# A change to a kernel

A Trainium2 kernel in raw Bass. Each change is traced through the code before it is run; then its result is given, and at the end why.

## The inputs

From the reference program:

~~~python
kernel_name = 'mk_adj_preln_d1_adj_128_a03a24'
_drawn_inputs = setup_inputs
def setup_inputs(seed: int = 0):
    np.random.seed(seed)
    _w = jnp.asarray
    def _rec_inputs():
        import jax
        import jax.numpy as jnp
        _gk = jax.random.key(seed)
        x = -0.000929 + 1 * jax.random.normal(jax.random.fold_in(_gk, 1), (8192, 128), jnp.float32)
        _a = jax.random.bernoulli(jax.random.fold_in(_gk, 2), 0.000976562, (8192, 8192))
        _a = jnp.logical_or(_a, jnp.eye(8192, dtype=bool))
        _af = _a.astype(jnp.float32)
        _af = _af * jax.random.uniform(jax.random.fold_in(_gk, 3), (8192, 8192), jnp.float32, 0.05, 1e+09)
        adj = _af
        return x, adj
    x, adj = _rec_inputs()
    def _L0_gnn_setup():
        import jax, jax.numpy as jnp
        import numpy as np
        N, F_IN, F_OUT, H = (8192, 128, 128, 4)
        NEG = -1000000000.0
        key = jax.random.key(seed)
        k1, k2, k3, k4, k5 = jax.random.split(key, 5)
        x = jax.random.normal(k1, (N, F_IN), dtype=jnp.float32)
        edge = jax.random.uniform(k2, (N, N)) < 0.05
        mask = jnp.where(edge, 0.0, NEG).astype(jnp.float32)
        def xavier(k, shape, fan_in, fan_out):
            lim = float(np.sqrt(6.0 / (fan_in + fan_out)))
            return jax.random.uniform(k, shape, minval=-lim, maxval=lim, dtype=jnp.float32)
        W = xavier(k3, (H, F_IN, F_OUT), F_IN, F_OUT)
        a_src = xavier(k4, (H, F_OUT), F_OUT, 1)
        a_tgt = xavier(k5, (H, F_OUT), F_OUT, 1)
        return {'x': x, 'mask': mask, 'W': W, 'a_src': a_src, 'a_tgt': a_tgt}
    _L0_gnn_all = _L0_gnn_setup()
    _L0_gnn_in = {k: v for k, v in _L0_gnn_all.items() if k in ('W', 'a_src', 'a_tgt', )}
    del _L0_gnn_all
    return {
        "x": x,
        "adj": adj,
        "L0_gnn_W": _L0_gnn_in["W"],
        "L0_gnn_a_src": _L0_gnn_in["a_src"],
        "L0_gnn_a_tgt": _L0_gnn_in["a_tgt"],
    }
def setup_inputs(seed=0):
    import zlib
    import numpy as np
    out = dict(_drawn_inputs(seed))
    spreads = {}
    factors = {}
    for name, (base, spread) in spreads.items():
        noise = np.random.default_rng([zlib.crc32(name.encode()), seed]).standard_normal(out[name].shape)
        drawn = base * np.exp(spread * noise) if base else spread * noise
        out[name] = jnp.asarray(drawn.astype(out[name].dtype))
    for name, factor in factors.items():
        out[name] = (out[name] * factor).astype(out[name].dtype)
    return out
~~~

## The kernel

This version passes the check below. Parts that the changes do not touch are left out, as marked.

~~~python
from contextlib import ExitStack
import concourse.bass as bass
from concourse import mybir
P = 128
F32 = mybir.dt.float32
F16 = mybir.dt.float16
FP8 = mybir.dt.float8e5
I32 = mybir.dt.int32
U32 = mybir.dt.uint32
ALU = mybir.AluOpType
ACT = mybir.ActivationFunctionType
AX = mybir.AxisListType
EPS = 1e-5
SLOPE = 0.2
KAPPA = 2.0 ** -5
GAP = 16.5 / KAPPA
UNDERFLOW = 105.0
ROUNDING = 2.0 ** -22
HSCALE = 2.0 ** 12
class Arena:
    def __init__(self, tensor, start=0):
        self.tensor, self.at = tensor, start
    def take(self, dims, dt=F32, size=4):
        count = 1
        for d in dims:
            count *= d
        words = count * size // 4
        assert self.at + words <= self.tensor.shape[1], (self.at, words)
        v = self.tensor[:, self.at:self.at + words]
        self.at += words
        if dt != F32:
            v = v.bitcast(dt)
        names = "abcd"[:len(dims)]
        if len(dims) > 1:
            v = v.rearrange("p (" + " ".join(names) + ") -> p " + " ".join(names),
                            **{n: d for n, d in zip(names, dims)})
        return v
def gat_kernel(nc, x, adj, W, a_src, a_tgt, out):
    N, F = x.shape
    H, _, O = W.shape
    NT = N // P
    CH = 8
    NC = NT // CH
    assert F == P and O == P and H * O == 512 and NT % (2 * CH) == 0
    with ExitStack() as ctx:
        def sb(name, shape, dt=F32):
            return ctx.enter_context(nc.sbuf_tensor(name, shape, dt))
        c = dict(N=N, F=F, H=H, O=O, NT=NT, CH=CH, NC=NC)
        c["w_sb"] = sb("w_sb", [P, H, O])
        c["wst"] = sb("wst", [P, 2 * H])
        c["ident"] = sb("ident", [P, P])
        c["ones"] = sb("ones", [P, P])
# ... lines 53 to 56 left out
        c["arena"] = sb("arena", [P, 52150])
# ... lines 58 to 60 left out
        c["psum"] = [ctx.enter_context(nc.psum_tensor(f"ps{b}", [P, 1024], F32)) for b in range(4)]
        peaked_path(nc, ctx, c, W, a_src, a_tgt)
        dense_path(nc, ctx, c)
def peaked_path(nc, ctx, c, W, a_src, a_tgt):
    N, F, H, O, NT = (c[k] for k in ("N", "F", "H", "O", "NT"))
    w_sb, wst, ident, ones, mean, rstd, nmr, flag = (
        c[k] for k in ("w_sb", "wst", "ident", "ones", "mean", "rstd", "nmr", "flag"))
    x_t, out_t, adj_t = (c[k] for k in ("x_t", "out_t", "adj_t"))
    NP = 4
    PT = NT // NP
    G = 8
    RT = NT // G
    RC = RT * P
    NS = 4
    def sem(name):
        return ctx.enter_context(nc.semaphore(name))
    sums = nc.dram_tensor("sums", [N + P, F], F32).ap()
    sums_t = sums.rearrange("(t p) f -> p t f", p=P)
    A = Arena(c["arena"])
    h = A.take([NT, F])
    S0 = A.at
    strips = A.take([NS, NT, P])
    rowmax = A.take([RT, P])
    place = A.take([RC])
    range_at = A.take([G])
    dummy = A.take([1])
    earlier = A.take([P])
    cert = A.take([2, G + 1])
    hist = A.take([NT, G + 1])
    cmx = A.take([2])
    in_range = A.take([2])
    base = A.take([2])
    junk8 = A.take([2, G])
    junk = A.take([P])
    idx = A.take([2])
# ... lines 96 to 101 left out
    bad = A.take([4])
    tot = A.take([NT])
    wsq = A.take([2 * H])
    flag_f = A.take([1])
    a_bc = A.take([2, H, O])
    a_w = A.take([2, H, O])
    stats = A.take([NT, 6])
    half = A.take([NT])
    var = A.take([NT])
    D = Arena(c["arena"], S0)
    BT = 4
    agg = D.take([NT, F])
    stage = D.take([2, RC])
    x_rows = D.take([2, RT, F])
    v = D.take([2, BT, H, O])
    e = D.take([2, H, O])
    s2 = D.take([2, BT, 2, O])
    s1 = D.take([2, BT, O])
    osb = D.take([2, RT, O])
    assert D.at <= S0 + NS * NT * P
    turned_ps = [c["psum"][b][:, :].rearrange("p (t i) -> p t i", i=P) for b in range(2)]
    cells_ps = c["psum"][2]
    idx_ps = c["psum"][3][:, 0:P]
    sum_ps = c["psum"][3][:, 512:512 + F]
    proj_ps = [c["psum"][b // 2][:, (b % 2) * 512:(b % 2 + 1) * 512] for b in range(4)]
    agg_ps = [c["psum"][2 + b] for b in range(2)]
    s_w = sem("weights_landed")
    s_x = [sem(f"x{i}_landed") for i in range(NP)]
    s_ones = sem("ones_set")
    s_ident = sem("ident_set")
    s_zero = sem("zero_set")
    s_const = sem("constants_set")
    s_cleared = sem("sums_cleared")
    s_set = sem("setup_vector")
    s_sqrt = sem("setup_sqrt")
    s_stat = sem("layernorm_statistics")
    f_in = [sem(f"strip_piece{i}_landed") for i in range(NS * NP)]
    f_turn = sem("range_turned")
    f_exp = sem("range_exped")
    f_kept = sem("cert_kept")
    f_h = sem("h_tile")
    f_max = sem("strip_max")
    f_mt = sem("maxima_turned")
    f_mx = sem("column_max")
    f_nb = sem("bias_ready")
    f_up = sem("place_in_range")
    f_base = sem("range_found")
    f_idx = sem("row_found")
    f_idt = sem("rows_found_turned")
    f_same = sem("same_rows_found")
    f_dup = sem("duplicates_counted")
    f_target = sem("target_rows")
    f_sum = sem("same_rows_summed")
    f_rows = sem("summands_ready")
# ... lines 156 to 161 left out
    t_p = sem("tail_projected")
    t_v = sem("tail_v")
    t_e = sem("tail_exp")
    t_u = sem("tail_exp_below_one")
    t_m = sem("tail_elu")
    t_s2 = sem("tail_two_heads")
    t_s1 = sem("tail_head_sum")
    t_o = sem("tail_rows")
    t_out = [sem(f"tail_stored{b}") for b in range(2)]
    g_d = sem("check_vector")
    g_n = sem("check_norms")
    g_b = sem("check_turned")
    def strips_of(engine, body):
        for u in range(NS):
            body(u, u, u > 0, True)
        with engine.Fori(1, NT // NS - 1) as g:
            for u in range(NS):
                body(g * NS + u, u, True, True)
        for u in range(NS):
            body(NT - NS + u, u, True, u < NS - 1)
    def added_before(engine, s):
        if not isinstance(s, int) or s > 0:
            engine.wait_ge(f_added, s * 16)
    def tail_of(engine, body):
        with engine.Fori(0, G // 2 - 1) as kk:
            body(kk, True)
        body(G // 2 - 1, False)
    def landed(s, u):
        return (s - u) * (16 // NS) + 16
    NB = 2 * RT // BT
    CHECKS = 18
    with nc.Block() as block:
        @block.sync
        def _(sp):
            sp.sem_inc(f_turn, NS * G)
            def strip(s, u):
                for i in range(NP):
                    sp.wait_ge(f_turn, s * G + (i + 1) * (G // NP))
                    sp.dma_start(strips[:, u, i * PT:(i + 1) * PT, :],
                                 adj_t[:, i * PT:(i + 1) * PT, bass.ds(s * P, P)]).then_inc(f_in[u * NP + i], 16)
            strip(0, 0)
            sp.dma_start(w_sb[:, :, :], W.rearrange("h f o -> f h o")).then_inc(s_w, 16)
            sp.dma_start(a_bc[:, 0], a_src.partition_broadcast(P)).then_inc(s_w, 16)
            sp.dma_start(a_bc[:, 1], a_tgt.partition_broadcast(P)).then_inc(s_w, 16)
            for i in range(NP):
                sp.dma_start(h[:, i * PT:(i + 1) * PT, :], x_t[:, i * PT:(i + 1) * PT, :]).then_inc(s_x[i], 16)
            strip(1, 1)
            sp.wait_ge(s_zero, 1)
            sp.dma_start(sums_t, zero.unsqueeze(1).to_broadcast([P, NT + 1, F])).then_inc(s_cleared, 16)
            for u in range(2, NS):
                strip(u, u)
            with sp.Fori(1, NT // NS) as g:
                for u in range(NS):
                    strip(g * NS + u, u)
            sp.wait_ge(f_turn, (NT + NS) * G)
            for q in range(2):
                sp.dma_start(x_rows[:, q], x_t[:, q * RT:(q + 1) * RT, :]).then_inc(t_x[q], 16)
            sp.wait_ge(f_added, NT * 16)
            for k in range(G):
                sp.dma_start(agg[:, k * RT:(k + 1) * RT, :], sums_t[:, k * RT:(k + 1) * RT, :]).then_inc(t_agg[k], 16)
            def tail(kk, more):
                for q in range(2):
                    sp.wait_ge(t_o, (kk * 2 + q + 1) * (RT // BT))
                    if more:
                        sp.dma_start(x_rows[:, q], x_t[:, bass.ds((kk * 2 + q + 2) * RT, RT), :]).then_inc(t_x[q], 16)
                    sp.dma_start(out_t[:, bass.ds((kk * 2 + q) * RT, RT), :], osb[:, q]).then_inc(t_out[q], 16)
            tail_of(sp, tail)
            for q in range(2):
                sp.wait_ge(t_out[q], 16 * (G // 2 + 1))
        @block.gpsimd
        def _(pool):
            pool.memset(zero, 0.0).then_inc(s_zero, 1)
            pool.memset(ones[:, :], 1.0).then_inc(s_ones, 1)
            pool.wait_ge(s_ones, 1)
            pool.affine_select(ident[:, :], ones[:, :], pattern=[[-1, P]], compare_op=ALU.is_equal,
                               fill=0.0, base=0, channel_multiplier=1).then_inc(s_ident, 1)
            pool.iota(place, [[1, RC]], 0, 0, allow_small_or_imprecise_dtypes=True)
            pool.iota(range_at, [[RC, G]], 0, 0, allow_small_or_imprecise_dtypes=True)
            pool.iota(dummy, [[0, 1]], N, 1, allow_small_or_imprecise_dtypes=True)
            pool.iota(junk, [[0, P]], N, 1, allow_small_or_imprecise_dtypes=True).then_inc(s_const, 1)
            pool.wait_ge(s_const, 1)
            pool.affine_select(earlier, junk, pattern=[[-1, P]], compare_op=ALU.is_gt,
                               fill=0.0, base=0, channel_multiplier=1).then_inc(s_const, 1)
            pool.sem_inc(f_kept, 2)
            pool.sem_inc(t_s1, 2)
            pool.sem_inc(t_out[0], 16)
            pool.sem_inc(t_out[1], 16)
            def former(s, q):
                pool.wait_ge(f_exp, s * G + 2)
                pool.tensor_copy(hist[:, bass.ds(s - 1, 1), :], cert[:, q, :].unsqueeze(1)).then_inc(f_kept, 1)
                pool.wait_ge(f_rows, s + 1)
                pool.wait_ge(f_target, s + 1)
                added_before(pool, s - 1)
                pool.sem_inc(w_pool, 1)
                pool.indirect_dma_start(sums, bass.IndirectOffsetOnAxis(target[:, q, :], 0), rows[:, q, :], None,
                                        compute_op=ALU.add).then_inc(f_added, 16)
            def strip(s, u, has_former, has_next):
                if has_former:
                    former(s, (u + 1) % 2)
            pool.wait_ge(s_cleared, 16)
            strips_of(pool, strip)
            former(NT, 1)
            def tail(kk, more):
                for b in range(NB):
                    n = kk * NB + b
                    pool.wait_ge(t_m, (n + 1) * BT + 2)
                    pool.wait_ge(t_s1, n + 1)
                    pool.tensor_tensor(s2[:, b % 2], v[:, b % 2, :, 0:2, :], v[:, b % 2, :, 2:4, :], ALU.add).then_inc(t_s2, 1)
                    pool.wait_ge(t_s2, n + 3)
                    pool.tensor_tensor(s1[:, b % 2], s2[:, b % 2, :, 0, :], s2[:, b % 2, :, 1, :], ALU.add).then_inc(t_s1, 1)
            tail_of(pool, tail)
        @block.tensor
        def _(pe):
            def turn_maxima(s):
                pe.wait_ge(f_max, s + 1)
                pe.wait_ge(f_up, s + 1)
                for u in range(RT):
                    mm = pe.transpose(cells_ps[:, u * P:(u + 1) * P], rowmax[:, u, :], ident[:, :])
                mm.then_inc(f_mt, 1)
            def turn_idx(s, q):
                pe.wait_ge(f_idx, s)
                pe.transpose(idx_ps, idx[:, q:q + 1].to_broadcast([P, P]), ident[:, :]).then_inc(f_idt, 1)
            def sum_same(s):
                pe.wait_ge(f_same, s)
                pe.wait_ge(f_h, s)
                pe.wait_ge(f_rows, s)
                pe.matmul(sum_ps, same, h[:, bass.ds(s - 1, 1), :].rearrange("p t f -> p (t f)"),
                          start=True, stop=True).then_inc(f_sum, 1)
            def strip(s, u, has_former, has_next):
                for r in range(G):
                    pe.wait_ge(f_exp, s * G + r + 1)
                    if r % (G // NP) == 0:
                        pe.wait_ge(f_in[u * NP + r // (G // NP)], landed(s, u))
                    for m in range(RT):
                        mm = pe.transpose(turned_ps[r % 2][:, m, :], strips[:, u, r * RT + m, :], ident[:, :])
                    mm.then_inc(f_turn, 1)
                    if has_former and r == 5:
                        turn_idx(s, (u + 1) % 2)
                if has_next:
                    turn_maxima(s + 1)
                if has_former:
                    sum_same(s)
            def turn_sums(k):
                pe.wait_ge(t_agg[k], 16)
                for m in range(RT):
                    mm = pe.transpose(agg_ps[k % 2][:, m * P:(m + 1) * P], agg[:, k * RT + m, :], ident[:, :])
                mm.then_inc(t_turn, 1)
            def tail(k):
                pe.wait_ge(t_stage, k + 1)
                for m in range(RT):
                    pe.wait_ge(t_v, k * RT + m + 1)
                    pe.matmul(proj_ps[m % 4], stage[:, k % 2, m * P:(m + 1) * P],
                              w_sb[:, :, :].rearrange("f h o -> f (h o)"), start=True, stop=True).then_inc(t_p, 1)
                if k + 2 < G:
                    turn_sums(k + 2)
            pe.sem_inc(f_sum, 1)
            pe.wait_ge(s_ident, 1)
            turn_maxima(0)
            strips_of(pe, strip)
            turn_idx(NT, 1)
            sum_same(NT)
            pe.wait_ge(f_exp, NT * G + 2)
            pe.wait_ge(g_d, 1)
            pe.matmul(proj_ps[3][:, 0:2 * H], ones[:, :], wsq[:, :], start=True, stop=True).then_inc(g_n, 1)
            pe.wait_ge(g_d, CHECKS - 2)
            pe.transpose(proj_ps[2][0:1, 0:P], bad[:, 0:1], ident[:, :]).then_inc(g_b, 1)
            pe.wait_ge(f_rows, NT + 1)
            turn_sums(0)
            turn_sums(1)
            pe.wait_ge(g_d, CHECKS)
            for k in range(G):
                tail(k)
        @block.scalar
        def _(act):
            def h_tile(s):
                tile = h[:, bass.ds(s, 1), :].rearrange("p t f -> p (t f)")
                act.activation(tile, tile, ACT.Relu, scale=rstd[:, bass.ds(s, 1)],
                               bias=nmr[:, bass.ds(s, 1)]).then_inc(f_h, 1)
            def strip(s, u, has_former, has_next):
                q = u % 2
                act.wait_ge(f_nb, s + 1)
                act.wait_ge(f_kept, s + 1)
                for r in range(G):
                    act.wait_ge(f_turn, s * G + r + 1 + NS * G)
                    act.activation(turned_ps[r % 2], turned_ps[r % 2], ACT.Exp, scale=KAPPA, bias=cert[:, q, G:G + 1],
                                   accum_out=cert[:, q, r:r + 1]).then_inc(f_exp, 1)
                if not has_former:
                    act.wait_ge(s_set, 4)
                    act.activation(half[:, :], var[:, :], ACT.Sqrt).then_inc(s_sqrt, 1)
                    act.wait_ge(s_stat, 4)
                if has_former:
                    copy_sum(s, (u + 1) % 2)
                h_tile(s)
            def copy_sum(s, q):
                act.wait_ge(f_sum, s + 1)
                added_before(act, s - 2)
                act.copy(rows[:, q, :], sum_ps).then_inc(f_rows, 1)
            def stage_sums(k, q):
                act.wait_ge(t_turn, k + 1)
                act.copy(stage[:, q, :], agg_ps[q][:, :]).then_inc(t_stage, 1)
            def tail(kk, more):
                for m in range(2 * RT):
                    n = kk * 2 * RT + m
                    act.wait_ge(t_v, n + 5)
                    act.wait_ge(t_m, n + 1)
                    act.activation(e[:, m % 2], v[:, m // BT % 2, m % BT], ACT.Exp).then_inc(t_e, 1)
                    act.wait_ge(t_e, n + 1)
                    act.activation(e[:, m % 2], e[:, m % 2], ACT.Relu, scale=-1.0, bias=1.0).then_inc(t_u, 1)
                    if more and m % RT == RT - 1:
                        stage_sums(kk * 2 + m // RT + 2, m // RT)
            act.sem_inc(f_exp, 2)
            act.sem_inc(f_rows, 1)
            strips_of(act, strip)
            copy_sum(NT, 1)
            stage_sums(0, 0)
            stage_sums(1, 1)
            tail_of(act, tail)
        @block.vector
        def _(dve):
            def strip_max(s, u, part):
                if part == 0:
                    for i in range(NP):
                        dve.wait_ge(f_in[u * NP + i], landed(s, u))
                us = slice(part * RT // 2, (part + 1) * RT // 2)
                ins = dve.tensor_reduce(rowmax[:, us, :],
                                        strips[:, u].rearrange("p (r u) c -> p u c r", u=RT)[:, us], AX.X, ALU.max)
                if part:
                    ins.then_inc(f_max, 1)
            def column_max(s, q):
                dve.wait_ge(f_mt, s + 1)
                dve.tensor_reduce(cmx[:, q:q + 1], cells_ps[:, :], AX.X, ALU.max).then_inc(f_mx, 1)
                dve.wait_ge(f_mx, s + 1)
                dve.wait_ge(f_kept, s + 1)
                dve.tensor_scalar(cert[:, q, G:G + 1], cmx[:, q:q + 1], -KAPPA, None, ALU.mult).then_inc(f_nb, 1)
                dve.scalar_tensor_tensor(cells_ps[:, :], cells_ps[:, :], cmx[:, q:q + 1], place,
                                         ALU.is_equal, ALU.mult, accum_out=in_range[:, q:q + 1]).then_inc(f_up, 1)
            def find_row(s, q):
                dve.wait_ge(f_exp, s * G + 2)
                dve.scalar_tensor_tensor(junk8[:, q, :], cert[:, q, 0:G], 0.5, range_at,
                                         ALU.is_ge, ALU.mult, accum_out=base[:, q:q + 1]).then_inc(f_base, 1)
                dve.wait_ge(f_base, s)
                dve.wait_ge(f_up, s + 1)
                dve.wait_ge(f_target, s)
                dve.tensor_scalar(idx[:, q:q + 1], base[:, q:q + 1], in_range[:, q:q + 1], N - 1.0,
                                  ALU.add, ALU.min).then_inc(f_idx, 1)
            def find_same(s, q):
                dve.wait_ge(f_idt, s)
                dve.wait_ge(f_sum, s)
                dve.tensor_scalar(same, idx_ps, idx[:, q:q + 1], None, ALU.is_equal).then_inc(f_same, 1)
                dve.scalar_tensor_tensor(junk, idx_ps, idx[:, q:q + 1], earlier,
                                         ALU.is_equal, ALU.mult, accum_out=dup[:, q:q + 1]).then_inc(f_dup, 1)
                dve.wait_ge(f_dup, s)
                added_before(dve, s - 2)
                dve.tensor_scalar(target[:, q, :], dup[:, q:q + 1], dummy, idx[:, q:q + 1],
                                  ALU.min, ALU.max).then_inc(f_target, 1)
            def strip(s, u, has_former, has_next):
                if has_next:
                    strip_max(s + 1, (u + 1) % NS, 0)
                if has_former:
                    find_row(s, (u + 1) % 2)
                if has_next:
                    strip_max(s + 1, (u + 1) % NS, 1)
                if has_former:
                    find_same(s, (u + 1) % 2)
                if has_next:
                    column_max(s + 1, (u + 1) % 2)
            def tail(kk, more, first=False):
                def elu(n, m):
                    dve.wait_ge(t_u, n + 1)
                    tile = v[:, m // BT % 2, m % BT]
                    dve.scalar_tensor_tensor(tile, e[:, m % 2], -1.0, tile, ALU.mult, ALU.max).then_inc(t_m, 1)
                def finish(m):
                    back = 1 if m < 0 else 0
                    b = m // BT + back * NB
                    q, at = b * BT // RT, b * BT % RT
                    dve.wait_ge(t_s1, (kk - back) * NB + b + 3)
                    dve.wait_ge(t_x[q], (kk - back + 1) * 16)
                    dve.wait_ge(t_out[q], (kk - back + 1) * 16)
                    dve.scalar_tensor_tensor(osb[:, q, at:at + BT, :], s1[:, b % 2], 1.0 / H,
                                             x_rows[:, q, at:at + BT, :], ALU.mult, ALU.add).then_inc(t_o, 1)
                for m in range(2 * RT):
                    n = kk * 2 * RT + m
                    if m % BT == 0 and not (first and m < 2 * BT):
                        finish(m - 2 * BT)
                    dve.wait_ge(t_p, n + 1)
                    if m % BT == 0:
                        dve.wait_ge(t_s2, kk * NB + m // BT + 1)
                    dve.tensor_tensor(v[:, m // BT % 2, m % BT],
                                      h[:, n, :].unsqueeze(1).to_broadcast([P, H, O]),
                                      proj_ps[m % 4].rearrange("p (h o) -> p h o", h=H), ALU.add).then_inc(t_v, 1)
                    if m > 1:
                        elu(n - 2, m - 2)
                for m in range(2 * RT - 2, 2 * RT):
                    elu(kk * 2 * RT + m, m)
                if not more:
                    finish(2 * RT - 2 * BT)
                    finish(2 * RT - BT)
            dve.sem_inc(f_up, 1)
            dve.sem_inc(f_target, 1)
            dve.sem_inc(t_v, 4)
            dve.sem_inc(t_m, 2)
            dve.sem_inc(t_s2, 2)
            dve.wait_ge(s_const, 2)
            strip_max(0, 0, 0)
            strip_max(0, 0, 1)
            column_max(0, 0)
            dve.wait_ge(s_w, 48)
            for k in range(2):
                ins = dve.tensor_tensor(a_w[:, k], w_sb[:, :, :], a_bc[:, k], ALU.mult)
            ins.then_inc(s_set, 1)
            dve.wait_ge(s_set, 1)
            dve.tensor_reduce(wst[:, :].rearrange("p (k h) -> p k h", k=2), a_w, AX.X, ALU.add).then_inc(s_set, 1)
            dve.wait_ge(s_set, 2)
            dve.tensor_tensor(wsq, wst[:, :], wst[:, :], ALU.mult).then_inc(g_d, 1)
            for i in range(NP):
                dve.wait_ge(s_x[i], 16)
                for t in range(i * PT, (i + 1) * PT):
                    ins = dve.bn_stats(stats[:, t, :], h[:, t, :])
            ins.then_inc(s_set, 1)
            dve.wait_ge(s_set, 3)
            me, qe, mo, qo = (stats[:, :, i] for i in (1, 2, 4, 5))
            dve.tensor_tensor(mean[:, :], me, mo, ALU.add)
            dve.tensor_tensor(half, me, mo, ALU.subtract)
            dve.tensor_tensor(var, qe, qo, ALU.add).then_inc(s_stat, 1)
            dve.wait_ge(s_stat, 1)
            dve.tensor_scalar(mean[:, :], mean[:, :], 0.5, None, ALU.mult)
            dve.tensor_scalar(var, var, 1.0 / F, EPS, ALU.mult, ALU.add)
            dve.scalar_tensor_tensor(half, half, 0.25, half, ALU.mult, ALU.mult).then_inc(s_stat, 1)
            dve.wait_ge(s_stat, 2)
            dve.tensor_tensor(var, var, half, ALU.add).then_inc(s_set, 1)
            dve.wait_ge(s_sqrt, 1)
            dve.reciprocal(rstd[:, :], half).then_inc(s_stat, 1)
            dve.wait_ge(s_stat, 3)
            dve.scalar_tensor_tensor(nmr[:, :], mean[:, :], -1.0, rstd[:, :], ALU.mult, ALU.mult).then_inc(s_stat, 1)
            strips_of(dve, strip)
            find_row(NT, 1)
# ... lines 498 to 500 left out
            count = [1]
            def done(ins):
                ins.then_inc(g_d, 1)
                count[0] += 1
                dve.wait_ge(g_d, count[0])
            done(dve.tensor_reduce(tot, hist[:, :, 0:G], AX.X, ALU.add))
            done(dve.tensor_scalar(tot, tot, 1.0, None, ALU.not_equal))
            done(dve.tensor_reduce(bad[:, 1:2], tot, AX.X, ALU.max))
            done(dve.tensor_reduce(lim, hist[:, :, G], AX.X, ALU.max))
            done(dve.tensor_reduce(neg, hist[:, :, G], AX.X, ALU.min))
            done(dve.tensor_scalar(neg, neg, -1.0, None, ALU.mult))
            done(dve.tensor_tensor(lim, lim, neg, ALU.max))
            done(dve.tensor_scalar(lim, lim, -ROUNDING / KAPPA, GAP - UNDERFLOW, ALU.mult, ALU.add))
            done(dve.tensor_scalar(lim, lim, 0.0, None, ALU.max))
            done(dve.tensor_tensor(lim, lim, lim, ALU.mult))
            dve.wait_ge(g_n, 1)
            done(dve.tensor_reduce(nrm, proj_ps[3][:, 0:2 * H], AX.X, ALU.max))
            done(dve.tensor_scalar(nrm, nrm, 4.0 * F * 1.02, None, ALU.mult))
            done(dve.tensor_tensor(nrm, nrm, lim, ALU.is_lt))
            done(dve.tensor_scalar(bad[:, 2:3], nrm, -1.0, 1.0, ALU.mult, ALU.add))
            done(dve.tensor_tensor(bad[:, 0:1], bad[:, 1:2], bad[:, 2:3], ALU.max))
            dve.wait_ge(g_b, 1)
            done(dve.tensor_reduce(flag_f[0:1, 0:1], proj_ps[2][0:1, 0:P], AX.X, ALU.max))
            done(dve.tensor_copy(flag[:, :], flag_f[0:1, 0:1]))
            assert count[0] == CHECKS
            dve.wait_ge(f_h, NT)
            tail(0, True, first=True)
            with dve.Fori(1, G // 2 - 1) as kk:
                tail(kk, True)
            tail(G // 2 - 1, False)
def dense_path(nc, ctx, c):
    N, H, O, NT, CH, NC = (c[k] for k in ("N", "H", "O", "NT", "CH", "NC"))
    w_sb, wst, ident, rstd, nmr, flag, x_t, out_t, adj_t = (
        c[k] for k in ("w_sb", "wst", "ident", "rstd", "nmr", "flag", "x_t", "out_t", "adj_t"))
    def sem(name):
        return ctx.enter_context(nc.semaphore(name))
    A = Arena(c["arena"])
# ... lines 538 to 587 left out
    COMB = 4
    FINAL = 4
    def dense(eng, program):
        go = eng.value_load(flag[0:1, 0:1], min_val=0, max_val=1)
        with eng.If(go > 0):
            program(eng)
    def dense_sync(sp):
        sp.dma_start(h, x_t).then_inc(d_h0, 16)
        sp.sem_inc(d_out, 16)
        with sp.Fori(0, NT) as j:
            with sp.Fori(0, NC // 2) as c:
                for b in range(2):
                    n = j * NC + c * 2 + b
                    sp.wait_ge(d_turn, n + 1)
                    sp.dma_start(nat[b].rearrange("p (c j) -> p c j", c=CH),
                                 adj_t[:, bass.ds((c * 2 + b) * CH, CH), bass.ds(j * P, P)]).then_inc(d_nat[b], 16)
        with sp.Fori(0, NT) as t:
            sp.wait_ge(d_fin, t + 1)
            sp.dma_start(xrow, x_t[:, t, :]).then_inc(d_x, 16)
            with sp.Fori(0, NC // 2) as g:
                for b in range(2):
                    n = t * NC + g * 2 + b + S1
                    sp.wait_ge(d_turn, n + 1)
                    sp.dma_start(nat[b], adj_t[:, t, bass.ds((g * 2 + b) * CH * P, CH * P)]).then_inc(d_nat[b], 16)
            sp.wait_ge(d_fin, t + 2)
            sp.dma_start(out_t[:, t, :], fin).then_inc(d_out, 16)
        sp.wait_ge(d_out, (NT + 1) * 16)
    def dense_tensor(pe):
        def turn_h(k):
            pe.wait_ge(d_hc, k + 1)
            pe.transpose(pH, hc, ident[:, :]).then_inc(d_hps, 1)
            pe.wait_ge(d_hT, k + 1)
        def spread_src():
            for hd in range(H):
                mm = pe.matmul(pW[:, hd, :], w_bc[:, hd, :], hT, start=True, stop=True, skip_group_check=True)
            return mm
        def turn_adj(n, b, cycle):
            pe.wait_ge(d_nat[b], (cycle + 1) * 16)
            pe.wait_ge(d_z, n + 1)
            for c in range(CH):
                mm = pe.transpose(pT[b][:, c, :], nat[b][:, c * P:(c + 1) * P], ident[:, :])
            mm.then_inc(d_turn, 1)
        pe.sem_inc(d_turn, 2)
        pe.wait_ge(d_wbc, 1)
        with pe.Fori(0, NT) as t:
            turn_h(t)
            spread_src()
            pe.matmul(pH[:, 0:2 * H], hT, wst[:, :], start=True, stop=True).then_inc(d_small, 1)
        with pe.Fori(0, NT) as j:
            with pe.Fori(0, NC // 2) as c:
                for b in range(2):
                    turn_adj(j * NC + c * 2 + b, b, j * (NC // 2) + c)
        with pe.Fori(0, NT) as t:
            turn_h(t + NT)
            pe.matmul(pW[:, :, :], hT, w_sb[:, :, :].rearrange("f h o -> f (h o)"),
                      start=True, stop=True).then_inc(d_small, 1)
        with pe.Fori(0, NT) as t:
            turn_h(t + 2 * NT)
            spread_src().then_inc(d_small, 1)
            pe.wait_ge(d_v, t + 1)
            for gg in range(NC // 2):
                for b in range(2):
# ... lines 650 to 653 left out
                    for c in range(CH):
                        for hd in range(H):
                            mm = pe.matmul(pO[:, hd, :], z[:, hd, c, :], proj[:, g * CH + c, hd, :],
                                           start=(g == 0 and c == 0 and hd == 0), stop=(g == NC - 1 and c == CH - 1),
                                           skip_group_check=True)
                    mm.then_inc(d_zfree, 1)
    def dense_scalar(act):
        def copy_h(k, t):
            act.copy(hc, h[:, t, :]).then_inc(d_hc, 1)
            act.wait_ge(d_hps, k + 1)
            act.copy(hT, pH).then_inc(d_hT, 1)
            act.wait_ge(d_small, k + 1)
# ... lines 666 to 670 left out
        with act.Fori(0, NT) as j:
            with act.Fori(0, NC) as c:
                n = j * NC + c
                act.wait_ge(d_s, n + 1)
                for hd in range(H):
                    ins = act.activation(z[:, hd], z[:, hd], ACT.Exp, bias=nsmax[:, c, hd:hd + 1],
                                         accum_out=csum[:, c, hd:hd + 1])
                ins.then_inc(d_zfree, 1)
            act.wait_ge(d_comb, j * COMB + 2)
            act.activation(nsmax, nsmax, ACT.Exp).then_inc(d_combe, 1)
        with act.Fori(0, NT) as t:
            copy_h(t + NT, t)
            act.wait_ge(d_comb, NT * COMB + t + 2)
        with act.Fori(0, NT) as t:
            copy_h(t + 2 * NT, t)
            act.copy(src_row[:, :, :], pW[:, :, :]).then_inc(d_small_out, 1)
            with act.Fori(0, NC) as g:
                n = t * NC + g + S1
                act.wait_ge(d_s, n + 1)
                act.activation(z[:, :, :, :], z[:, :, :, :], ACT.Exp).then_inc(d_e, 1)
            act.wait_ge(d_v, t + 2)
            act.activation(e[:, :, :], v[:, :, :], ACT.Exp).then_inc(d_ve, 1)
    def dense_vector(dve):
        def scores(n, src, tgt, T):
            dve.wait_ge(d_zfree, n + 1)
            dve.tensor_tensor(z[:, :, :, :], src, tgt, ALU.add).then_inc(d_u, 1)
            dve.wait_ge(d_u, n + 1)
            dve.scalar_tensor_tensor(z[:, :, :, :], z[:, :, :, :], SLOPE, z[:, :, :, :],
                                     ALU.mult, ALU.max).then_inc(d_l, 1)
            dve.wait_ge(d_l, n + 1)
            dve.wait_ge(d_turn, n + 3)
            dve.tensor_tensor(z[:, :, :, :], z[:, :, :, :],
                              T[:, :, :].rearrange("p (g c) i -> p g c i", g=1).to_broadcast([P, H, CH, P]),
                              ALU.add).then_inc(d_z, 1)
            dve.wait_ge(d_z, n + 3)
        dve.wait_ge(d_h0, 16)
        with dve.Fori(0, NT) as t:
            dve.tensor_scalar(h[:, t, :], h[:, t, :], rstd[:, bass.ds(t, 1)], nmr[:, bass.ds(t, 1)],
                              ALU.mult, ALU.add).then_inc(d_h, 1)
        dve.wait_ge(d_h, NT)
        dve.tensor_scalar(h, h, 0.0, None, ALU.max).then_inc(d_h, 1)
        dve.sem_inc(d_z, 2)
        dve.sem_inc(d_zfree, 1)
        dve.sem_inc(d_v, 1)
        dve.sem_inc(d_fin, 1)
        for hd in range(H):
            ins = dve.tensor_copy(w_bc[:, hd, :], wst[:, hd:hd + 1].to_broadcast([P, P]))
        ins.then_inc(d_wbc, 1)
        dve.wait_ge(d_small_out, NT)
        with dve.Fori(0, NT) as j:
            with dve.Fori(0, NC // 2) as cc:
                for b in range(2):
# ... lines 723 to 726 left out
                    dve.tensor_reduce(smax, z[:, :, :, :].rearrange("p h c i -> p h (c i)"), AX.X,
                                      ALU.max).then_inc(d_u2, 1)
                    dve.wait_ge(d_u2, n + 1)
                    dve.tensor_scalar(nsmax[:, c, :], smax, -1.0, None, ALU.mult).then_inc(d_s, 1)
            dve.wait_ge(d_zfree, j * NC + NC + 1)
            dve.tensor_reduce(nmax[:, j, :], nsmax.rearrange("p c h -> p h c"), AX.X,
                              ALU.min).then_inc(d_comb, 1)
            dve.wait_ge(d_comb, j * COMB + 1)
            dve.scalar_tensor_tensor(nsmax, nsmax, -1.0,
                                     nmax[:, j, :].unsqueeze(1).to_broadcast([P, NC, H]),
                                     ALU.mult, ALU.add).then_inc(d_comb, 1)
            dve.wait_ge(d_combe, j + 1)
            dve.tensor_tensor(csum[:, :, :], csum[:, :, :], nsmax, ALU.mult).then_inc(d_comb, 1)
# ... lines 740 to 778 left out
        def _(sp):
            dense(sp, dense_sync)
        @block.tensor
        def _(pe):
            dense(pe, dense_tensor)
        @block.scalar
        def _(act):
            dense(act, dense_scalar)
        @block.vector
        def _(dve):
            dense(dve, dense_vector)
_INS = ["x", "adj", "L0_gnn_W", "L0_gnn_a_src", "L0_gnn_a_tgt"]
def kernel(**inputs):
# ... lines 792 to 796 left out
    for name in _INS:
        a = np.ascontiguousarray(inputs[name])
        arrays[f"in_{name}"] = a
        args.append(nc.dram_tensor(f"in_{name}", a.shape, mybir.dt.from_np(a.dtype), kind="ExternalInput").ap())
    shape = inputs["x"].shape
    args.append(nc.dram_tensor("out", shape, F32, kind="ExternalOutput").ap())
# ... lines 803 to 806 left out
~~~

## The check

Each version is built for the chip and then run in the instruction-level simulator with its race detector on. The run must end, and the outputs must be finite and agree with the reference within bounds. A version can fail by a data race, a semaphore race, a deadlock, NaN or inf, wrong values, a read of memory that it has not written, or a refusal by the build. The simulator fills memory that was never written with NaN and refuses most reads of bytes that still belong to an earlier tile. The race detector takes semaphore waits and drains, with what follows from them, as order. Queue order serves between TensorE's matmuls and transposes, except in the row-tile case below; on another engine it does not order a compute instruction's write after an earlier compute instruction's read, whatever the distance. It also counts as data races, when nothing orders them, two engines on one PSUM bank and 32-partition quadrant, reads included; two matmuls from different row tiles of one tiling mode into one bank and quadrant; and two Pool instructions in which different Q7 cores both read or both write the same 16 partitions, the cores being counted from each operand's start partition. A wait on an engine's compute instruction covers its earlier compute instructions. Most reads of SBUF or PSUM bytes last written under another tensor's name are refused, padding included.

## Change 1, to the kernel above

~~~diff
--- before.py
+++ after.py
@@ -80,6 +80,7 @@
     h = A.take([NT, F])
     S0 = A.at
     strips = A.take([NS, NT, P])
+    half_max = A.take([NT // 2, P])
     rowmax = A.take([RT, P])
     place = A.take([RC])
     range_at = A.take([G])
@@ -113,17 +114,17 @@
     agg = D.take([NT, F])
     stage = D.take([2, RC])
     x_rows = D.take([2, RT, F])
-    v = D.take([2, BT, H, O])
-    e = D.take([2, H, O])
+    v = D.take([2 * RT // BT, BT, H, O])
+    e = D.take([2, 2, H, O])
     s2 = D.take([2, BT, 2, O])
-    s1 = D.take([2, BT, O])
+    s1 = D.take([2 * RT // BT, BT, O])
     osb = D.take([2, RT, O])
     assert D.at <= S0 + NS * NT * P
     turned_ps = [c["psum"][b][:, :].rearrange("p (t i) -> p t i", i=P) for b in range(2)]
     cells_ps = c["psum"][2]
     idx_ps = c["psum"][3][:, 0:P]
     sum_ps = c["psum"][3][:, 512:512 + F]
-    proj_ps = [c["psum"][b // 2][:, (b % 2) * 512:(b % 2 + 1) * 512] for b in range(4)]
+    proj_ps = [c["psum"][b] for b in range(2)]
     agg_ps = [c["psum"][2 + b] for b in range(2)]
     s_w = sem("weights_landed")
     s_x = [sem(f"x{i}_landed") for i in range(NP)]
@@ -140,6 +141,7 @@
     f_exp = sem("range_exped")
     f_kept = sem("cert_kept")
     f_h = sem("h_tile")
+    f_pairs = sem("pairs_max")
     f_max = sem("strip_max")
     f_mt = sem("maxima_turned")
     f_mx = sem("column_max")
@@ -195,7 +197,7 @@
         def _(sp):
             sp.sem_inc(f_turn, NS * G)
             def strip(s, u):
-                for i in range(NP):
+                for i in (0, 2, 1, 3):
                     sp.wait_ge(f_turn, s * G + (i + 1) * (G // NP))
                     sp.dma_start(strips[:, u, i * PT:(i + 1) * PT, :],
                                  adj_t[:, i * PT:(i + 1) * PT, bass.ds(s * P, P)]).then_inc(f_in[u * NP + i], 16)
@@ -264,11 +266,11 @@
             def tail(kk, more):
                 for b in range(NB):
                     n = kk * NB + b
-                    pool.wait_ge(t_m, (n + 1) * BT + 2)
+                    pool.wait_ge(t_m, (n + 1) * (BT // 2) + 2)
                     pool.wait_ge(t_s1, n + 1)
-                    pool.tensor_tensor(s2[:, b % 2], v[:, b % 2, :, 0:2, :], v[:, b % 2, :, 2:4, :], ALU.add).then_inc(t_s2, 1)
-                    pool.wait_ge(t_s2, n + 3)
-                    pool.tensor_tensor(s1[:, b % 2], s2[:, b % 2, :, 0, :], s2[:, b % 2, :, 1, :], ALU.add).then_inc(t_s1, 1)
+                    pool.tensor_tensor(s2[:, b % 2], v[:, b, :, 0:2, :], v[:, b, :, 2:4, :], ALU.add).then_inc(t_s2, 1)
+                    pool.wait_ge(t_s2, n + NB + 1)
+                    pool.tensor_tensor(s1[:, b], s2[:, b % 2, :, 0, :], s2[:, b % 2, :, 1, :], ALU.add).then_inc(t_s1, 1)
             tail_of(pool, tail)
         @block.tensor
         def _(pe):
@@ -308,10 +310,13 @@
                 mm.then_inc(t_turn, 1)
             def tail(k):
                 pe.wait_ge(t_stage, k + 1)
-                for m in range(RT):
-                    pe.wait_ge(t_v, k * RT + m + 1)
-                    pe.matmul(proj_ps[m % 4], stage[:, k % 2, m * P:(m + 1) * P],
-                              w_sb[:, :, :].rearrange("f h o -> f (h o)"), start=True, stop=True).then_inc(t_p, 1)
+                for m in range(0, RT, 2):
+                    pe.wait_ge(t_v, (k * RT + m) // 2 + 1)
+                    for i in range(2):
+                        mm = pe.matmul(proj_ps[m // 2 % 2][:, i * H * O:(i + 1) * H * O],
+                                       stage[:, k % 2, (m + i) * P:(m + i + 1) * P],
+                                       w_sb[:, :, :].rearrange("f h o -> f (h o)"), start=True, stop=True)
+                    mm.then_inc(t_p, 1)
                 if k + 2 < G:
                     turn_sums(k + 2)
             pe.sem_inc(f_sum, 1)
@@ -322,9 +327,9 @@
             sum_same(NT)
             pe.wait_ge(f_exp, NT * G + 2)
             pe.wait_ge(g_d, 1)
-            pe.matmul(proj_ps[3][:, 0:2 * H], ones[:, :], wsq[:, :], start=True, stop=True).then_inc(g_n, 1)
+            pe.matmul(proj_ps[1][:, 512:512 + 2 * H], ones[:, :], wsq[:, :], start=True, stop=True).then_inc(g_n, 1)
             pe.wait_ge(g_d, CHECKS - 2)
-            pe.transpose(proj_ps[2][0:1, 0:P], bad[:, 0:1], ident[:, :]).then_inc(g_b, 1)
+            pe.transpose(proj_ps[1][0:1, 0:P], bad[:, 0:1], ident[:, :]).then_inc(g_b, 1)
             pe.wait_ge(f_rows, NT + 1)
             turn_sums(0)
             turn_sums(1)
@@ -360,15 +365,15 @@
                 act.wait_ge(t_turn, k + 1)
                 act.copy(stage[:, q, :], agg_ps[q][:, :]).then_inc(t_stage, 1)
             def tail(kk, more):
-                for m in range(2 * RT):
-                    n = kk * 2 * RT + m
-                    act.wait_ge(t_v, n + 5)
+                for w in range(RT):
+                    n = kk * RT + w
+                    act.wait_ge(t_v, n + 3)
                     act.wait_ge(t_m, n + 1)
-                    act.activation(e[:, m % 2], v[:, m // BT % 2, m % BT], ACT.Exp).then_inc(t_e, 1)
+                    act.activation(e[:, w % 2], v[:, 2 * w // BT, 2 * w % BT:2 * w % BT + 2], ACT.Exp).then_inc(t_e, 1)
                     act.wait_ge(t_e, n + 1)
-                    act.activation(e[:, m % 2], e[:, m % 2], ACT.Relu, scale=-1.0, bias=1.0).then_inc(t_u, 1)
-                    if more and m % RT == RT - 1:
-                        stage_sums(kk * 2 + m // RT + 2, m // RT)
+                    act.activation(e[:, w % 2], e[:, w % 2], ACT.Relu, scale=-1.0, bias=1.0).then_inc(t_u, 1)
+                    if more and w % (RT // 2) == RT // 2 - 1:
+                        stage_sums(kk * 2 + w // (RT // 2) + 2, w // (RT // 2))
             act.sem_inc(f_exp, 2)
             act.sem_inc(f_rows, 1)
             strips_of(act, strip)
@@ -378,15 +383,21 @@
             tail_of(act, tail)
         @block.vector
         def _(dve):
-            def strip_max(s, u, part):
-                if part == 0:
-                    for i in range(NP):
+            def strip_max(s, u, step):
+                if step < 2:
+                    for i in (step, step + 2):
                         dve.wait_ge(f_in[u * NP + i], landed(s, u))
-                us = slice(part * RT // 2, (part + 1) * RT // 2)
-                ins = dve.tensor_reduce(rowmax[:, us, :],
-                                        strips[:, u].rearrange("p (r u) c -> p u c r", u=RT)[:, us], AX.X, ALU.max)
-                if part:
-                    ins.then_inc(f_max, 1)
+                    t = slice(step * NT // 4, (step + 1) * NT // 4)
+                    dve.tensor_tensor(half_max[:, t, :], strips[:, u, t, :],
+                                      strips[:, u, t.start + NT // 2:t.stop + NT // 2, :], ALU.max).then_inc(f_pairs, 1)
+                elif step == 2:
+                    dve.wait_ge(f_pairs, s * 3 + 2)
+                    dve.tensor_tensor(half_max[:, 0:NT // 4, :], half_max[:, 0:NT // 4, :],
+                                      half_max[:, NT // 4:NT // 2, :], ALU.max).then_inc(f_pairs, 1)
+                else:
+                    dve.wait_ge(f_pairs, s * 3 + 3)
+                    dve.tensor_tensor(rowmax[:, :, :], half_max[:, 0:RT, :], half_max[:, RT:2 * RT, :],
+                                      ALU.max).then_inc(f_max, 1)
             def column_max(s, q):
                 dve.wait_ge(f_mt, s + 1)
                 dve.tensor_reduce(cmx[:, q:q + 1], cells_ps[:, :], AX.X, ALU.max).then_inc(f_mx, 1)
@@ -417,19 +428,22 @@
             def strip(s, u, has_former, has_next):
                 if has_next:
                     strip_max(s + 1, (u + 1) % NS, 0)
+                    strip_max(s + 1, (u + 1) % NS, 1)
                 if has_former:
                     find_row(s, (u + 1) % 2)
                 if has_next:
-                    strip_max(s + 1, (u + 1) % NS, 1)
+                    strip_max(s + 1, (u + 1) % NS, 2)
+                    strip_max(s + 1, (u + 1) % NS, 3)
                 if has_former:
                     find_same(s, (u + 1) % 2)
                 if has_next:
                     column_max(s + 1, (u + 1) % 2)
             def tail(kk, more, first=False):
-                def elu(n, m):
-                    dve.wait_ge(t_u, n + 1)
-                    tile = v[:, m // BT % 2, m % BT]
-                    dve.scalar_tensor_tensor(tile, e[:, m % 2], -1.0, tile, ALU.mult, ALU.max).then_inc(t_m, 1)
+                def elu(w):
+                    dve.wait_ge(t_u, kk * RT + w + 1)
+                    tiles = v[:, 2 * w // BT, 2 * w % BT:2 * w % BT + 2].rearrange("p t h o -> p (t h o)")
+                    dve.scalar_tensor_tensor(tiles, e[:, w % 2].rearrange("p t h o -> p (t h o)"), -1.0, tiles,
+                                             ALU.mult, ALU.max).then_inc(t_m, 1)
                 def finish(m):
                     back = 1 if m < 0 else 0
                     b = m // BT + back * NB
@@ -437,33 +451,34 @@
                     dve.wait_ge(t_s1, (kk - back) * NB + b + 3)
                     dve.wait_ge(t_x[q], (kk - back + 1) * 16)
                     dve.wait_ge(t_out[q], (kk - back + 1) * 16)
-                    dve.scalar_tensor_tensor(osb[:, q, at:at + BT, :], s1[:, b % 2], 1.0 / H,
+                    dve.scalar_tensor_tensor(osb[:, q, at:at + BT, :], s1[:, b], 1.0 / H,
                                              x_rows[:, q, at:at + BT, :], ALU.mult, ALU.add).then_inc(t_o, 1)
-                for m in range(2 * RT):
-                    n = kk * 2 * RT + m
-                    if m % BT == 0 and not (first and m < 2 * BT):
-                        finish(m - 2 * BT)
+                for w in range(RT):
+                    n = kk * RT + w
+                    m = 2 * w
+                    if m % BT == 0 and not (first and m < 3 * BT):
+                        finish(m - 3 * BT)
                     dve.wait_ge(t_p, n + 1)
                     if m % BT == 0:
                         dve.wait_ge(t_s2, kk * NB + m // BT + 1)
-                    dve.tensor_tensor(v[:, m // BT % 2, m % BT],
-                                      h[:, n, :].unsqueeze(1).to_broadcast([P, H, O]),
-                                      proj_ps[m % 4].rearrange("p (h o) -> p h o", h=H), ALU.add).then_inc(t_v, 1)
-                    if m > 1:
-                        elu(n - 2, m - 2)
-                for m in range(2 * RT - 2, 2 * RT):
-                    elu(kk * 2 * RT + m, m)
+                    dve.tensor_tensor(v[:, m // BT, m % BT:m % BT + 2],
+                                      h[:, bass.ds(2 * n, 2), :].unsqueeze(2).to_broadcast([P, 2, H, O]),
+                                      proj_ps[w % 2].rearrange("p (t h o) -> p t h o", t=2, h=H), ALU.add).then_inc(t_v, 1)
+                    if w > 1:
+                        elu(w - 2)
+                elu(RT - 2)
+                elu(RT - 1)
                 if not more:
-                    finish(2 * RT - 2 * BT)
-                    finish(2 * RT - BT)
+                    for b in range(NB - 3, NB):
+                        finish(b * BT)
             dve.sem_inc(f_up, 1)
             dve.sem_inc(f_target, 1)
-            dve.sem_inc(t_v, 4)
+            dve.sem_inc(t_v, 2)
             dve.sem_inc(t_m, 2)
-            dve.sem_inc(t_s2, 2)
+            dve.sem_inc(t_s2, NB)
             dve.wait_ge(s_const, 2)
-            strip_max(0, 0, 0)
-            strip_max(0, 0, 1)
+            for step in range(4):
+                strip_max(0, 0, step)
             column_max(0, 0)
             dve.wait_ge(s_w, 48)
             for k in range(2):
@@ -514,13 +529,13 @@
             done(dve.tensor_scalar(lim, lim, 0.0, None, ALU.max))
             done(dve.tensor_tensor(lim, lim, lim, ALU.mult))
             dve.wait_ge(g_n, 1)
-            done(dve.tensor_reduce(nrm, proj_ps[3][:, 0:2 * H], AX.X, ALU.max))
+            done(dve.tensor_reduce(nrm, proj_ps[1][:, 512:512 + 2 * H], AX.X, ALU.max))
             done(dve.tensor_scalar(nrm, nrm, 4.0 * F * 1.02, None, ALU.mult))
             done(dve.tensor_tensor(nrm, nrm, lim, ALU.is_lt))
             done(dve.tensor_scalar(bad[:, 2:3], nrm, -1.0, 1.0, ALU.mult, ALU.add))
             done(dve.tensor_tensor(bad[:, 0:1], bad[:, 1:2], bad[:, 2:3], ALU.max))
             dve.wait_ge(g_b, 1)
-            done(dve.tensor_reduce(flag_f[0:1, 0:1], proj_ps[2][0:1, 0:P], AX.X, ALU.max))
+            done(dve.tensor_reduce(flag_f[0:1, 0:1], proj_ps[1][0:1, 0:P], AX.X, ALU.max))
             done(dve.tensor_copy(flag[:, :], flag_f[0:1, 0:1]))
             assert count[0] == CHECKS
             dve.wait_ge(f_h, NT)
~~~

### Trace

1. Hunks in order:
- Arena: `half_max` [32,128] is added before `rowmax`.
- D arena: `v` becomes [4,4,4,128], `e` [2,2,4,128], `s1` [4,4,128].
- PSUM: `proj_ps` becomes two 1024-word tensors, psum[0] and psum[1].
- `f_pairs` is added.
- SP issues strip pieces in the order 0, 2, 1, 3.
- Pool tail: `t_m` counts pairs; `v` and `s1` are indexed by `b`; the `t_s2` offset is NB.
- PE tail: two matmuls per `t_v` wait and one `t_p` per pair. The two check outputs are renamed.
- Scalar tail: one Exp and one Relu per pair.
- Vector: `strip_max` in four steps; `elu` and the adds per pair, with `finish` lagging three blocks; new initial increments.
- The check reads are renamed.

2. Constants: NT=64, NP=4, PT=16, G=8, RT=8, RC=1024, NS=4, BT=4, NB=4.
Arena: h 8192, strips to 40960, `half_max` to 45056, `rowmax` 46080, `place` 47104, then to `idx` 47987. The printed takes after the gap add 77+2048+384+128, giving 50624 without lines 96 to 101. The names used but not printed (same 128, rows 256, zero 128, dup, target, lim, neg, nrm) suggest about 519 words, so about 51143 of 52150, or 204572 of 208600 bytes. Those lines are left out, but their uses leave roughly 4000 bytes.
D: 8192+2048+2048+8192+2048+2048+2048+2048 = 28672, against 32768. The assert holds.

3. Is the tree maximum the same value? Old: `rowmax[u]` = max over r of strip tile r*8+u. New: tile t with t+32, then 16 with 16, then 8 with 8. All foldings are multiples of 8 tiles, so u is kept. Step 0 reads tiles 0–15 and 32–47, pieces 0 and 2, as waited by `for i in (step, step + 2)`; step 1 reads pieces 1 and 3. Equal.

4. Are the steps ordered on VectorE, where the Trainium skill's VectorE page says the drain does not make a read-after-write safe? `f_pairs` gains 3 per strip. s=0 waits 2 then 3; s=1 waits 5 then 6; s=63 waits 191 then 192. Each names exactly the preceding producer.
Write after read: step 0 of strip s+1 overwrites `half_max[0:16]`, read by step 3 of strip s. Between them `column_max(s)` waits `f_mt >= s+1`, and PE issued that after `f_max >= s+1`, which step 3 increments. Closed. The same `f_mt` wait frees `rowmax`.

5. Can a DMA overwrite a strip still being reduced? Strip 4, piece 0 waits `f_turn` 34, two turns of strip 0. PE starts turning strip s only after `turn_maxima(s)`, which waited `f_max` s+1, and step 3 follows steps 0–2 by waits. Closed.
The new order makes piece 1 wait behind 38 instead of 36, which is stronger. Strip 3 needs at most 32, the initial value, so nothing blocks at the start. At s=4, PE's strip 0 depends on nothing from strip 4, so no cycle arises. Each piece keeps its own semaphore and `landed` value.

6. Projection banks. Pair j goes to `proj_ps[j % 2]`; each matmul fills one 512-word bank, as the PSUM page requires. PE waits `t_v` j+1 with 2 initial, so j−1 adds are done and pair j−2 is read. j=0 needs 1, j=2 needs 3, j=31 needs 32. Vector waits `t_p` n+1, and PE matmuls complete in order, so the increment on the second covers both. Vector's read spans both banks of one tensor while PE writes the other tensor. Closed.
First use: psum[0] follows the last Exp through `f_exp` NT*G+2; psum[1] follows the checks through `g_d` CHECKS. The renamed check slices are physically identical: old index 3 was psum[1][512:], old index 2 psum[1][0:512].

7. New operands: `h[:, bass.ds(2 * n, 2), :].unsqueeze(2)` broadcasts to [P,2,4,128], matching `v[:, m // BT, m % BT:m % BT + 2]`. Three free dims, one PSUM input. The largest index is 62 plus 2 tiles. In `elu`, two tiles of `v` and one `e` slot are each 1024 contiguous words, so the merge is valid.

8. Scalar: Exp n waits `t_v` n+3, so pair n is written, and `t_m` n+1, so `elu` n−2 is done and `e[w%2]` is free. Relu waits `t_e` n+1. `elu` waits `t_u` n+1. Trip w=0 waits 3 and 1; w=2 waits 5 and 3, that is `elu` 0, which Vector issues right after add 2. No cycle.
`stage_sums` falls at w=3 and w=7 for k+2 and k+3. At w=3 it needs PE's pair 3, hence add 1 only. The `stage` overwrite follows `t_turn`, issued after tail(k)'s matmuls.

9. Pool and `v`: block n waits `t_m` 2(n+1)+2, so the `elu`s of pairs 2n and 2n+1 are done. `t_s1` n+1 frees `s2[b%2]` from block n−2. `t_s2` n+5 with 4 initial is this block's own `s2`. Vector reuses `v[b]` at kk after `t_s2` 4kk+b+1, that is after block (kk−1, b); at kk=0 the values are 1 to 4, met by the initial increment. Closed.

10. Does the longer lag let Pool overwrite `s1[b]` before `finish` read it? In a middle trip, `finish` at w=0,2,4,6 gets m = −12, −8, −4, 0, hence b = 1, 2, 3 of kk−1 and 0 of kk. Pool writes `s1[b]` at kk after `elu(2b+1)`. For b=1, `elu(3)` is issued at w=5, after `finish` at w=0; b=2, w=7 against w=2; b=3, the end against w=4; b=0, w=3 against the previous trip's w=6. The `t_m` wait covers earlier Vector instructions. Closed.
First trip: only m=12 finishes b=0. Last: `range(NB - 3, NB)` finishes 1, 2, 3. Every block is finished once, in order.

11. Stores: SP waits `t_o` 4kk+2 for q=0, met by b=1 at w=0 of kk+1, and reloads `x_rows[0]` before `finish` of b=0 at w=6, which waits `t_x[0]` and `t_out[0]` at (kk+2)*16. For q=1, 4kk+4 is met at w=4. No circular wait.

12. `s1` and `osb` now lie at D words 24576–28672, which is strip slot 3, unused by the tail before. Could strip 63 still be read there? Every writer follows `t_p`, which PE increments after its last strip transposes; Vector's own reads ended before `f_mt`. Closed.

13. No fault is found. The riskiest access is Pool's write of `s1[:, b]` under the three-block lag, closed by `pool.wait_ge(t_m, (n + 1) * (BT // 2) + 2)` after `finish` in Vector order. The residual risk is the unprinted arena lines and the builder's handling of `2 * n`. The forecast is a pass.

Verdict before the run: it passes the check (chance of passing: 90 in 100).

### Result

The version passed the check.

## Why change 1 passed

A near version failed with a data race:

~~~text
RaceCondition: Single-core race (core 0)
WRITE(arena) without proper synchronization with prior op READ(arena) which is DVE instruction #880, but this WRITE is only synchronized with DVE instructions through #879.
Prior Instruction I-3161 : DVE TensorScalarPtr wait:S[tail_stored0]>=R[DVE_tmp_3157] out=[dt.float32@arena_set+34304:[[52150, 128], [1, 512]]] in=[dt.float32@arena_set+33280:[[52150, 128], [1, 512]], 0.25, dt.float32@arena_set+18944:[[52150, 128], [1, 512]]] op0=AluOpType.mult reverse0=False op1=AluOpType.add reverse1=False apply_transpose=False is_tensor_scalar_addr=False is_scalar_tensor_tensor=True is_tensor_tensor_scan=False negate_second_output=False  update:S[tail_rows]++1
[cut]
~~~

From that version to this one:

~~~diff
--- before.py
+++ after.py
@@ -118,5 +118,5 @@
     e = D.take([2, 2, H, O])
     s2 = D.take([2, BT, 2, O])
-    s1 = D.take([2, BT, O])
+    s1 = D.take([2 * RT // BT, BT, O])
     osb = D.take([2, RT, O])
     assert D.at <= S0 + NS * NT * P
@@ -271,5 +271,5 @@
                     pool.tensor_tensor(s2[:, b % 2], v[:, b, :, 0:2, :], v[:, b, :, 2:4, :], ALU.add).then_inc(t_s2, 1)
                     pool.wait_ge(t_s2, n + NB + 1)
-                    pool.tensor_tensor(s1[:, b % 2], s2[:, b % 2, :, 0, :], s2[:, b % 2, :, 1, :], ALU.add).then_inc(t_s1, 1)
+                    pool.tensor_tensor(s1[:, b], s2[:, b % 2, :, 0, :], s2[:, b % 2, :, 1, :], ALU.add).then_inc(t_s1, 1)
             tail_of(pool, tail)
         @block.tensor
@@ -452,5 +452,5 @@
                     dve.wait_ge(t_x[q], (kk - back + 1) * 16)
                     dve.wait_ge(t_out[q], (kk - back + 1) * 16)
-                    dve.scalar_tensor_tensor(osb[:, q, at:at + BT, :], s1[:, b % 2], 1.0 / H,
+                    dve.scalar_tensor_tensor(osb[:, q, at:at + BT, :], s1[:, b], 1.0 / H,
                                              x_rows[:, q, at:at + BT, :], ALU.mult, ALU.add).then_inc(t_o, 1)
                 for w in range(RT):
~~~

Pool refills `s1` while `finish` runs three blocks late, so the refill could most easily overtake the read. Pool's only order against Vector there is `pool.wait_ge(t_m, (n + 1) * (BT // 2) + 2)`: `elu` of pair 2n+1 is done, and with it every earlier Vector instruction. With `s1` four blocks deep, block n overwrites block n-4, whose `finish` comes at pair 2n-2, before that `elu`. The wait covers it.

In the near version `s1[:, b % 2]` made block n overwrite block n-2, whose `finish` comes at pair 2n+2. Inside a trip the `elu` lag of two pairs still put that read first. At a trip's end it did not: `elu(RT - 1)`, the increment that block 3 waits for, is issued before the next trip's first `finish`, which reads block 1.

The message's read fits: input 33280 is `s1` slot 1 in that layout, 18944 is `x_rows` slot 0 at tile 4, so b = 1. Order reached #879 and the read is #880, which fits the `elu` just ahead. The write is not printed; likely it is Pool's block 3.

The deciding rule, from the check's text and the message, is that a write must be ordered after another engine's earlier read of the same bytes by semaphore waits or drains, with what follows from them. In the kernel before the change `finish(m - 2 * BT)` read block 1 within its own trip.

On a chip. No chip run of this version is shown, and a pass in the simulator leaves that open.

The trace in hindsight. Step 10 decided it: it paired each `finish` with the `elu` that Pool waits for, block by block and across the trip boundary, which is exactly where the near version fails. Step 2's total rested on guessed sizes for left-out lines 96 to 101; the pass settles that the build found room, and that `bass.ds(2 * n, 2)` was accepted. The reordered strip loads raised neither a race nor a hang.

To carry over. When a consumer is delayed by another block over a rotating buffer, compare the producer's wait with the consumer's issue position at the loop's trip boundary too, where drained trailing instructions such as the last `elu` calls can release a slot before its delayed read.
